# A change to a kernel

A Trainium2 kernel in Tile. Each change is traced through the code before it is run; then its result is given, and at the end why.

## The inputs

From the reference program:

~~~python
kernel_name = 'mk_rec_standalone_d1_rec_9f20fc'
def setup_inputs(seed: int = 0):
    np.random.seed(seed)
    _w = jnp.asarray
    def _rec_inputs():
        import jax
        import jax.numpy as jnp
        _rk = jax.random.key(seed)
        r_sparse_embedding = -9.29491e-06 + 0.100016 * jax.random.normal(jax.random.fold_in(_rk, 1), (1024, 39, 64), jnp.float32)
        return r_sparse_embedding
    r_sparse_embedding = _rec_inputs()
    def _L0_rec_setup():
        import jax, jax.numpy as jnp
        import numpy as np
        B, F, E = (2048, 39, 64)
        HID = [64, 64, 64]
        def _cin_layer(Xk, X0, W, b):
            O = W.shape[0]
            Hk, Fdim = (Xk.shape[1], X0.shape[1])
            Wr = W.reshape(O, Hk, Fdim)
            return jnp.einsum('bhe,bfe,ohf->boe', Xk, X0, Wr) + b[None, :, None]
        key = jax.random.key(seed)
        ks = jax.random.split(key, 10)
        x = jax.random.normal(ks[0], (B, F, E), dtype=jnp.float32) * 0.1
        in0, in12 = (F * F, F * HID[0])
        W0 = jax.random.normal(ks[1], (HID[0], in0), dtype=jnp.float32) * 0.02
        b0 = jnp.zeros((HID[0],), dtype=jnp.float32)
        W1 = jax.random.normal(ks[2], (HID[1], in12), dtype=jnp.float32) * 0.02
        b1 = jnp.zeros((HID[1],), dtype=jnp.float32)
        W2 = jax.random.normal(ks[3], (HID[2], in12), dtype=jnp.float32) * 0.02
        b2 = jnp.zeros((HID[2],), dtype=jnp.float32)
        fc_w = jax.random.normal(ks[4], (1, sum(HID)), dtype=jnp.float32) * 0.05
        fc_b = jnp.zeros((1,), dtype=jnp.float32)
        return {'sparse_embedding': x, 'W0': W0, 'b0': b0, 'W1': W1, 'b1': b1, 'W2': W2, 'b2': b2, 'fc_w': fc_w, 'fc_b': fc_b}
    _L0_rec_all = _L0_rec_setup()
    _L0_rec_in = {k: v for k, v in _L0_rec_all.items() if k in ('W0', 'b0', 'W1', 'b1', 'W2', 'b2', 'fc_w', 'fc_b', )}
    del _L0_rec_all
    return {
        "r_sparse_embedding": r_sparse_embedding,
        "L0_rec_W0": _L0_rec_in["W0"],
        "L0_rec_b0": _L0_rec_in["b0"],
        "L0_rec_W1": _L0_rec_in["W1"],
        "L0_rec_b1": _L0_rec_in["b1"],
        "L0_rec_W2": _L0_rec_in["W2"],
        "L0_rec_b2": _L0_rec_in["b2"],
        "L0_rec_fc_w": _L0_rec_in["fc_w"],
        "L0_rec_fc_b": _L0_rec_in["fc_b"],
    }
~~~

## The kernel

This version passes the check below.

~~~python
from contextlib import ExitStack
from itertools import zip_longest
import concourse.bass as bass
import concourse.tile as tile
from concourse import mybir
from concourse._compat import with_exitstack
F32 = mybir.dt.float32
I32 = mybir.dt.int32
AF = mybir.ActivationFunctionType
ALU = mybir.AluOpType
AX = mybir.AxisListType
B, F, E, H = 1024, 39, 64, 64
FH = F * H
FT = F + 1
NG = 3
K = NG * F
NX = 128 - K
NT = 5
STEP = (0, 2, 2, 3, 1)
BASE = (0, 35, 11, 1, 17)
OFFSET = (0, 1, 3, 2, -1)
ONLY = 9
PAIRS = ((0, 1), (0, 2), (3, 1), (3, 2), (0, 4), (3, 4))
NPAIR = len(PAIRS)
SQUARE = 32
NCHUNK = NPAIR + 2
MM = 512
SUB = 1024
BLK = 2048
NA = 10
NQ = NA // 2
NW = 3
NF = F // NW
BB = BLK // E
SB = SUB // E
NBLK = B // BB
NTAB = 3
NY = 3
TILES = 4
ROWS = 128 // TILES
NPART = NBLK // 2
WHOLE = (0, 1, NPART - 1)
SHIFT = (0, 1, 2, 3, 7, 11, 15, 19)
NK, NG5 = 4, 5
REST = F - ROWS
LEFT = len(SHIFT)
RIGHT = LEFT + 1
NSLOT = RIGHT + NG5
ODD = NK * NG5 + NK
LINEAR = ODD + 1
NTURN = (LINEAR + TILES) // TILES
YB = B // 4
U_STEPS = ((10, -29), (20, -8), (23, -2), (25, -36), (28, 32))
V_STEPS = ((0, -3), (20, 6), (25, 33), (28, -35), (31, -39))
def label(i, row):
    if row < K:
        return (row % F + BASE[i] + STEP[i] * (row // F)) % F
    e = row - K
    if i == NT - 1 and e < ONLY:
        return F
    return 3 * e + (e >= ONLY) + (e > ONLY) + OFFSET[i]
def small_labels(r):
    u = 4 + r + 2 * min(r, 23) + sum(by for at, by in U_STEPS if r >= at)
    return u, u + sum(by for at, by in V_STEPS if r >= at)
def split(labels, taken):
    rows = []
    for row, ab in enumerate(labels):
        key = tuple(sorted(ab))
        if key not in taken:
            taken.add(key)
            rows.append((row, *ab))
    runs = []
    while rows:
        n = 1
        if len(rows) > 1:
            by = [y - x for x, y in zip(rows[0], rows[1])]
            kind = (rows[0][1] == rows[0][2], rows[0][2] == F)
            while (
                n < len(rows)
                and by[0] == 1
                and by[1] > 0
                and by[2] == (0 if kind[1] else by[1])
                and [y - x for x, y in zip(rows[n - 1], rows[n])] == by
                and (rows[n][1] == rows[n][2], rows[n][2] == F) == kind
            ):
                n += 1
        row, p, q = rows[0]
        runs.append((row, n, p, q, by[1] if n > 1 else 1, by[2] if n > 1 else 1))
        rows = rows[n:]
    return runs
_taken = set()
RUNS = [
    split([(label(i, row), label(k, row)) for row in range(128)], _taken) for i, k in PAIRS
]
RUNS.append(split([small_labels(r) for r in range(SQUARE)], _taken))
RUNS.append(split([(small_labels(r)[0], F) for r in range(SQUARE)], _taken))
assert _taken == {(a, b) for a in range(F) for b in range(a, FT)}
assert max(2 * s + b for s, b in zip(STEP, BASE)) <= F
@with_exitstack
def cin_kernel(ctx: ExitStack, tc: tile.TileContext, x, w0t, b0, w1, b1, w2, b2, fc_w, fc_b, out):
    nc = tc.nc
    PSUM = bass.MemoryType.PSUM
    DRAM = bass.MemoryType.DRAM
    const = ctx.enter_context(tc.tile_pool(name="const", bufs=1))
    dram = ctx.enter_context(tc.tile_pool(name="dram", bufs=1, space=DRAM))
    prods = ctx.enter_context(tc.tile_pool(name="prods", bufs=4))
    psum = ctx.enter_context(tc.tile_pool(name="psum", bufs=8, space=PSUM))
    ctx.enter_context(tc.manual_schedule())
    xv = x.rearrange("b f e -> f b e")
    xd = [dram.tile([2 * FT, BLK], F32, name=f"xd{k}") for k in range(NTAB)]
    xh = [dram.tile([F, SUB], F32, name=f"xh{k}") for k in range(2)]
    def bank(name):
        return psum.tile([128, MM], F32, name=name, tag="po")
    def load(n, engine=nc.sync):
        first = n % 2 * FT
        engine.dma_start(
            xd[n // 2 % NTAB][first : first + F].rearrange("f (b e) -> f b e", e=E),
            xv[:, n * BB : (n + 1) * BB, :],
        )
    def behind(work, product):
        if product is not None:
            info = mybir.DependencyInfo(mybir.DependencyClass.Sync, mybir.DependencyReason.DATA)
            tc.add_manual_dep(work.ins, product.ins.name, info, reason="one transfer per product")
    def gather_rows(dst, table, k, product=None):
        work = nc.gpsimd.indirect_dma_start(
            dst, None, table, bass.IndirectOffsetOnAxis(ap=lists[:, k : k + 1], axis=0)
        )
        behind(work, product)
    def tiles_of(n):
        return rt[(n + (n // 2 == NPART - 1)) % 2]
    def roll(n, tiles=range(NT), product=None):
        for i in tiles:
            k = n % 2 * NT + i
            gather_rows(tiles_of(n)[:, i], xd[n // 2 % NTAB][: FT if k < NT else 2 * FT], k, product)
    def roll_small(n):
        table = xd[n // 2 % NTAB].rearrange("f (t c) -> (f t) c", c=SUB)
        for k, dst in enumerate((ut, vt)):
            gather_rows(dst[n // 2 % 2], table, 2 * NT + k)
    wa = const.tile([128, NCHUNK, 3 * H], F32, name="wa")
    columns = const.tile([128, 3], F32, name="columns")
    v2 = const.tile([128, 128], F32, name="v2")
    v2v = v2.rearrange("p (low s b) -> p low s b", s=2, b=32)
    twice = const.tile([128, H, 2], F32, name="twice")
    b2s = const.tile([H, 1], F32, name="b2s")
    b1s = const.tile([128, 1], F32, name="b1s")
    b0s = const.tile([128, 1], F32, name="b0s")
    fc0s = columns[:, 1:2]
    fcb = const.tile([NY * 32, 1], F32, name="fcb")
    wfin = const.tile([H + F, 1], F32, name="wfin")
    kfin = const.tile([NY * 32, 1], F32, name="kfin")
    lists = const.tile([128, 2 * NT + 2], I32, name="lists")
    seat = const.tile([128, 1], F32, name="seat")
    place = const.tile([128, 1], I32, name="place")
    narrow = const.tile([128, NSLOT], I32, name="narrow")
    shift_of = const.tile([128, NSLOT], F32, name="shift_of")
    rt = [const.tile([128, NT, BLK], F32, name=f"r{k}") for k in range(2)]
    ut = [const.tile([128, SUB], F32, name=f"u{k}") for k in range(2)]
    vt = [const.tile([128, SUB], F32, name=f"v{k}") for k in range(2)]
    ones = const.tile([16, 2, 128], F32, name="ones")
    ones1 = const.tile([16, 2, 128], F32, name="ones1")
    both = const.tile([128, F * FT], F32, name="both")
    pairs = const.tile([128, NCHUNK, 128], F32, name="pairs")
    unit = const.tile([128, 128], F32, name="unit")
    def product(n, c, cols=slice(0, BLK), p=None):
        if p is None:
            p = prods.tile([128, BLK], F32, name="p", tag="p")
        if c < NPAIR:
            i, k = PAIRS[c]
            r = tiles_of(n)
            nc.vector.tensor_tensor(p[:, cols], r[:, i, cols], r[:, k, cols], ALU.mult)
        else:
            nc.vector.tensor_tensor(p[:, 0:SUB], ut[n // 2 % 2], vt[n // 2 % 2], ALU.mult)
        return p
    prep = tc.tile_pool(name="prep", bufs=1)
    with prep as prep:
        w2s = prep.tile([128, FH // 2], F32, name="w2s")
        w1s = prep.tile([128, FH // 2], F32, name="w1s")
        w0s = prep.tile([NW * F, NF * H], F32, name="w0s")
        flat = prep.tile([128, 4, NA, 32], F32, name="flat")
        fcrow = prep.tile([1, 3 * H], F32, name="fcrow")
        fcrow2 = prep.tile([1, 2, H, 2], F32, name="fcrow2")
        fc2 = prep.tile([128, H], F32, name="fc2")
        warm = prep.tile([1, 1], F32, name="warm")
        apart = prep.tile([128, 128], I32, name="apart")
        shifts = prep.tile([128, 3, NT], F32, name="shifts")
        steps_at = prep.tile([128, 2, 5], F32, name="steps_at")
        steps_by = prep.tile([128, 2, 5], F32, name="steps_by")
        lane = prep.tile([128, 1], I32, name="lane")
        parity = prep.tile([128, 2], I32, name="parity")
        mask = prep.tile([128, 2], F32, name="mask")
        nc.vector.memset(ones, 1.0)
        nc.vector.memset(fc2, 0.0)
        nc.vector.memset(v2, 0.0)
        nc.vector.memset(warm, 0.0)
        nc.vector.memset(wfin[0:H], 1.0)
        nc.sync.dma_start(fcrow, fc_w)
        def load_half(k):
            nc.scalar.dma_start(
                xh[k].rearrange("f (b e) -> b f e", e=E), x[k * SB : (k + 1) * SB]
            )
        nc.scalar.dma_start(w2s, w2.rearrange("o (s n) -> (o s) n", s=2))
        load_half(0)
        nc.scalar.dma_start(w0s, w0t.rearrange("b (s a) h -> (b s) (a h)", s=NW))
        nc.scalar.dma_start(w1s, w1.rearrange("o (s n) -> (o s) n", s=2))
        load_half(1)
        nc.gpsimd.iota(place, pattern=[[0, 1]], base=0, channel_multiplier=1)
        nc.gpsimd.iota(apart, pattern=[[1, 128]], base=0, channel_multiplier=-1)
        nc.scalar.copy(warm, warm)
        nc.scalar.copy(
            pairs.rearrange("p c n -> p (c n)"),
            nc.const_aps.tensor(0.0, (128, NCHUNK * 128), F32),
        )
        pv = [bank("pv") for _ in range(2)]
        pt = [bank("pt") for _ in range(2)] + pv
        idle = bank("idle")
        pw = [bank("pw") for _ in range(2)]
        small = bank("small")
        def spin(n=1, cols=MM // 2):
            for _ in range(n):
                nc.tensor.matmul(
                    idle[:, 0:cols],
                    nc.const_aps.tensor(1.0, (128, 128), F32),
                    nc.const_aps.tensor(1.0, (128, cols), F32),
                    start=True,
                    stop=True,
                )
        spin(3)
        spin(1, MM // 4)
        tmp = prep.tile([128, 16], F32, name="tmp")
        wide = prep.tile([128, 5, NT], F32, name="wide")
        fields_of = prep.tile([128, NT], F32, name="fields_of")
        used = [0]
        def new():
            used[0] += 1
            return tmp[:, used[0] - 1 : used[0]]
        def step(x, at, by, out=None):
            out = new() if out is None else out
            nc.vector.tensor_scalar(out, x, at, by, ALU.is_ge, ALU.mult)
            return out
        def fused(out, x, scalar, y, op0, op1):
            nc.vector.scalar_tensor_tensor(out, x, scalar, y, op0, op1)
        row, j, f0, late, v, extra = (new() for _ in range(6))
        nc.vector.tensor_scalar(parity[:, 1:2], place, 1, None, ALU.bitwise_and)
        nc.gpsimd.tensor_copy(mask[:, 1:2], parity[:, 1:2])
        nc.gpsimd.tensor_scalar(mask[:, 0:1], mask[:, 1:2], -1.0, 1.0, ALU.mult, ALU.add)
        for i in range(NT):
            at = OFFSET[i] - 3 * K + (0 if i < NT - 1 else -F)
            for k, by in enumerate((STEP[i], BASE[i], at)):
                nc.gpsimd.memset(shifts[:, k, i : i + 1], float(by))
        for k, by in enumerate((*SHIFT, ROWS, *(ROWS + by for by in SHIFT[NK - 1 :]))):
            nc.gpsimd.memset(shift_of[:, k : k + 1], float(by))
        one = ones[0:1, 0, 0:1]
        def double(dst, src):
            for s in range(2):
                nc.gpsimd.tensor_copy(dst[:, :, s], src)
        def turn(dst, row):
            nc.tensor.matmul(dst, row, one, start=True, stop=True)
        def turn_row(h, at, row, k):
            turn(small[h : h + H, at : at + 1], row[:, k * H : k * H + H])
        def turn_twice(at, row, k):
            turn(small[:, at : at + 1], row[:, k].rearrange("p h s -> p (h s)"))
        double(fcrow2[:, 1], fcrow[:, 2 * H : 3 * H])
        double(fcrow2[:, 0], fcrow[:, H : 2 * H])
        for k, series in enumerate((U_STEPS, V_STEPS)):
            for i, (at, by) in enumerate(series):
                nc.gpsimd.memset(steps_at[:, k, i : i + 1], float(at))
                nc.gpsimd.memset(steps_by[:, k, i : i + 1], float(by))
        bothv = both.rearrange("p (a b) -> p a b", b=FT)
        nc.gpsimd.memset(bothv[0:H, :, F], 0.0)
        first = pw[1][:, MM - 1 : MM]
        turn(first, fcrow2[:, 1].rearrange("p h s -> p (h s)"))
        spin(1, MM // 4)
        nc.vector.tensor_copy(row, place)
        step(row, F, 1.0, j)
        step(row, K + ONLY, 1.0, late)
        fused(j, row, 2.0 * F, j, ALU.is_ge, ALU.add)
        fused(v, row, float(K + ONLY + 1), late, ALU.is_ge, ALU.add)
        step(row, K, 1.0, extra)
        fused(f0, j, -float(F), row, ALU.mult, ALU.add)
        fused(v, row, 3.0, v, ALU.mult, ALU.add)
        nc.vector.tensor_scalar(wide[:, 0], shifts[:, 1], f0, None, ALU.add)
        nc.vector.tensor_scalar(wide[:, 3], shifts[:, 2], v, None, ALU.add)
        fused(wide[:, 1], shifts[:, 0], j, wide[:, 0], ALU.mult, ALU.add)
        nc.vector.tensor_scalar(
            wide[:, 3, NT - 1 : NT], wide[:, 3, NT - 1 : NT], late, float(F), ALU.mult, ALU.add
        )
        step(wide[:, 1], F, -float(F), wide[:, 2])
        nc.vector.tensor_tensor(wide[:, 1], wide[:, 1], wide[:, 2], ALU.add)
        nc.vector.tensor_tensor(wide[:, 4], wide[:, 3], wide[:, 1], ALU.subtract)
        fused(fields_of, wide[:, 4], extra, wide[:, 1], ALU.mult, ALU.add)
        nc.vector.tensor_copy(lists[:, 0:NT], fields_of)
        nc.vector.tensor_scalar(lists[:, NT : 2 * NT], fields_of, float(FT), None, ALU.add)
        nc.vector.tensor_scalar(fc2[:, 0::32], mask, first, None, ALU.mult)
        def fill_ones(k, engine, src):
            engine.dma_start(xd[k][F::FT].rearrange("r (p c) -> p r c", c=128), src)
        fill_ones(0, nc.gpsimd, ones)
        nc.vector.tensor_scalar(unit, apart, 0, None, ALU.is_equal)
        for h in (0, H):
            rows = slice(h, h + H)
            nc.vector.tensor_copy(
                twice[rows], unit[rows, rows].unsqueeze(2).to_broadcast([H, H, 2])
            )
        r, most, far = (new() for _ in range(3))
        both_of = prep.tile([128, 2], F32, name="both_of")
        jumps = prep.tile([128, 2], F32, name="jumps")
        nc.vector.tensor_scalar(lane, place, SQUARE - 1, None, ALU.bitwise_and)
        nc.vector.tensor_copy(r, lane)
        step(row, 32.0, 1.0, seat)
        nc.vector.tensor_scalar(steps_at, steps_at, r, None, ALU.is_le)
        nc.vector.tensor_scalar(most, r, 23.0, 2.0, ALU.min, ALU.mult)
        halves = [slice(0, SUB), slice(SUB, BLK)]
        for k, cols in enumerate(halves):
            for i in range(4):
                gather_rows(rt[0][:, i, cols], xh[k], i)
                if k and i == 1:
                    load(1, nc.gpsimd)
        for k in (1, 0):
            nc.sync.dma_start(xd[0][0:F, halves[k]], xh[k])
        roll(0, (4,))
        blocks = prep.tile([128, 2, 320], F32, name="blocks")
        w2v = w2s.rearrange("p (h f) -> p h f", f=F)
        for k in range(2):
            for u in range(2):
                f0 = u * 19 + k * 10
                nc.tensor.matmul(
                    pv[k][H * u : H * u + H, 0:320],
                    fc2,
                    w2v[:, :, f0 : f0 + 10],
                    start=True,
                    stop=True,
                )
        turn_twice(6, fcrow2, 0)
        spin(1, 3 * MM // 8)
        def turn_w0(k):
            n = min(128, NF * H - k * 128)
            nc.tensor.transpose(
                pw[k // 4][0:n, k % 4 * NW * F : (k % 4 + 1) * NW * F],
                w0s[:, k * 128 : k * 128 + n],
                unit[0 : NW * F, 0 : NW * F],
            )
        for k in range(2):
            nc.vector.transpose(
                blocks[:, k].rearrange("p (f h) -> p f h", h=32),
                pv[k][:, 0:320].rearrange("p (h f) -> p f h", f=10),
            )
        nc.vector.tensor_scalar(v2v[:, 0, :, F - 32], mask, small[:, 6:7], None, ALU.mult)
        nc.vector.tensor_tensor(steps_at, steps_at, steps_by, ALU.mult)
        fused(seat, row, 96.0, seat, ALU.is_ge, ALU.add)
        step(row, 64.0, 2.0 * FT - 1.0, far)
        nc.vector.tensor_reduce(jumps, steps_at, AX.X, ALU.add)
        fused(most, r, 4.0, most, ALU.add, ALU.add)
        column = blocks.rearrange("h k (f j) -> h (k f) j", j=32)[:, :, 0]
        def spread_v2(u, lo, n):
            rows = slice(H * u, H * u + H)
            nc.tensor.matmul(
                pv[u][:, 0:n],
                twice[rows].rearrange("p h s -> p (h s)"),
                column[rows, lo : lo + n],
                start=True,
                stop=True,
            )
        spread_v2(0, 0, 20)
        spread_v2(1, 1, 19)
        for k in range(7):
            turn_w0(k)
        for u, at, low, lo, n in ((0, 0, 1, 0, 20), (1, 0, 1, 20, 12), (1, 12, 0, 0, 7)):
            nc.vector.tensor_tensor(
                v2v[:, low, :, lo : lo + n],
                pv[u][:, at : at + n].unsqueeze(1).to_broadcast([128, 2, n]),
                mask.unsqueeze(2).to_broadcast([128, 2, n]),
                ALU.mult,
            )
        both3 = both.rearrange("p (s a b) -> p s a b", s=NW, b=FT)
        for k, n in enumerate((8, 5)):
            for t in range(2):
                m = (n + 1 - t) // 2
                nc.scalar.copy(
                    both3[0:H, :, 8 * k + t : 8 * k + t + 2 * m - 1 : 2, 0:F],
                    pw[k][H * t : H * t + H, 0 : m * NW * F].rearrange(
                        "h (a b s) -> h s a b", b=F, s=NW
                    ),
                )
        nc.vector.tensor_tensor(seat, seat, far, ALU.add)
        nc.vector.tensor_tensor(both_of[:, 0:1], most, jumps[:, 0:1], ALU.add)
        nc.vector.tensor_tensor(both_of[:, 1:2], both_of[:, 0:1], jumps[:, 1:2], ALU.add)
        nc.vector.tensor_scalar(lists[:, 2 * NT :], both_of, 2.0, seat, ALU.mult, ALU.add)
        roll_small(0)
        roll(1)
        for h in (0, H):
            nc.gpsimd.dma_start(b0s[h : h + H], b0.rearrange("(h o) -> h o", o=1))
        nc.gpsimd.dma_start(b1s, b1.rearrange("(h o) -> h o", o=1).to_broadcast([H, 2]))
        nc.gpsimd.dma_start(b2s, b2.rearrange("(h o) -> h o", o=1))
        nc.gpsimd.dma_start(
            fcb, fc_b.rearrange("(p o) -> p o", o=1).to_broadcast([NY * 32, 1])
        )
        fill_ones(2, nc.gpsimd, ones)
        w1v = w1s.rearrange("o (h f) -> o h f", f=F)
        groups = [(k, min(NA * k, F - NA)) for k in range(4)]
        for k, a in groups:
            nc.tensor.matmul(
                pt[k][:, 0 : 32 * NA],
                v2,
                w1v[:, :, a : a + NA],
                start=True,
                stop=True,
            )
        for h in (0, H):
            turn_row(h, 1, fcrow, 0)
        turn_row(0, 2, fcrow, 2)
        spin(3)
        for k, a in groups:
            nc.vector.transpose(
                flat[:, k], pt[k][:, 0 : 32 * NA].rearrange("p (h f) -> p f h", f=NA)
            )
        for k, a in groups:
            new = NA * k - a
            rows = slice(NA * k, a + NA)
            copy = nc.scalar.copy if k < 3 else nc.vector.tensor_copy
            copy(bothv[H:128, rows, 0:32], flat[H:128, k, new:])
            if k > 1:
                first = slice(0, 3) if k == 2 else slice(k, k + 1)
                nc.scalar.copy(
                    bothv[H:128, NA * first.start : rows.stop, 32:FT].rearrange(
                        "h (k a) b -> h k a b", k=first.stop - first.start
                    ),
                    flat[0:H, first, new:, 0 : FT - 32],
                )
        first = [prods.tile([128, BLK], F32, name="p", tag="p") for _ in range(3)]
    def weight_rows(c, some=slice(None)):
        for at, n, a, b, sa, sb in RUNS[c][some]:
            out = pairs[:, c, at : at + n]
            def diagonal(p, q, sp, sq):
                at, by = p * FT + q, sp * FT + sq
                return both[:, at : at + by * (n - 1) + 1 : by]
            if b == F or a == b:
                nc.scalar.copy(out, diagonal(a, b, sa, sb))
            else:
                nc.vector.tensor_tensor(
                    out, diagonal(a, b, sa, sb), diagonal(b, a, sb, sa), ALU.add
                )
    def spread(c):
        for n in (SQUARE, 2 * SQUARE):
            nc.scalar.copy(pairs[:, c, n : 2 * n], pairs[:, c, 0:n])
    turned = []
    def weight_turn(c):
        place = len(turned) % 4 * 128
        if not place:
            tr = bank("tr")
        else:
            tr = turned[-1]
        turned.append(tr)
        nc.tensor.transpose(tr[:, place : place + 128], pairs[:, c], unit)
        nc.scalar.copy(wa[:, c, 0 : 2 * H], tr[:, place : place + 2 * H])
        nc.scalar.copy(wa[:, c, 2 * H :], tr[:, place : place + H])
    work = ctx.enter_context(tc.tile_pool(name="work", bufs=2))
    late = ctx.enter_context(tc.tile_pool(name="late", bufs=1))
    ready = ctx.enter_context(tc.tile_pool(name="ready", bufs=4))
    wc = late.tile([128, NTURN, 2 * H], F32, name="wc")
    wn = late.tile([128, TILES, NTURN, 2 * H], F32, name="wn")
    slot_of = late.tile([128, NSLOT], F32, name="slot_of")
    wrap_of = late.tile([128, NSLOT], F32, name="wrap_of")
    lane_of = late.tile([128, 1], I32, name="lane_of")
    scratch = late.tile([128, 4], F32, name="scratch")
    sums = const.tile([H + F, B], F32, name="sums")
    po, g = {}, {}
    def open_block(n):
        if n not in po:
            po[n] = [bank("po") for _ in range(BLK // MM)]
    def multiply(n, c, p, quarters=range(BLK // MM)):
        open_block(n)
        for m in quarters:
            side = m % 2 * H
            nc.tensor.matmul(
                po[n][m],
                wa[:, c, side : side + 2 * H],
                p[:, bass.ts(m, MM)],
                start=n % 2 == 0 and c == 0,
                stop=n % 2 == 1 and c == NPAIR - 1,
            )
    def join(n, p):
        open_block(n + 1)
        def tiles(t, side):
            rows = slice(SQUARE * t, SQUARE * t + SQUARE)
            return rows, po[n + t // 2][2 * t % 4 + side]
        for side in range(2):
            for t in range(4):
                for half in range(2):
                    rows, dst = tiles(t, side)
                    at = (side + half) * H
                    nc.tensor.matmul(
                        dst[half * H : half * H + H],
                        wa[rows, NPAIR, at : at + H],
                        p[rows, bass.ts(side, MM)],
                        start=t >= 2,
                        stop=t < 2 and half == side,
                    )
        for t in range(4):
            for side in range(2):
                rows, dst = tiles(t, side)
                half = (1 - side) * H
                nc.tensor.matmul(
                    dst[half : half + H],
                    wa[rows, NPAIR + 1, H : 2 * H],
                    ut[n // 2 % 2][rows, bass.ts(side, MM)],
                    start=False,
                    stop=t < 2,
                )
    flat_pairs = pairs.rearrange("p c n -> p (c n)")
    def slot_lists():
        i, k, last, back = (scratch[:, m : m + 1] for m in range(4))
        found = []
        def due(do, *args):
            found.append(lambda: do(*args))
        scalar, tensor = nc.vector.tensor_scalar, nc.vector.tensor_tensor
        fused = nc.vector.scalar_tensor_tensor
        due(scalar, lane_of, place, ROWS - 1, None, ALU.bitwise_and)
        due(nc.vector.tensor_copy, i, lane_of)
        due(scalar, k, i, float(REST), None, ALU.is_ge)
        for m in (2, 3):
            due(fused, k, i, float(m * REST), k, ALU.is_ge, ALU.add)
        due(scalar, last, i, float(4 * REST), None, ALU.is_ge)
        due(tensor, k, k, last, ALU.add)
        due(scalar, slot_of, shift_of, i, None, ALU.add)
        due(scalar, back, k, -float(REST), None, ALU.mult)
        due(fused, back, last, -float(F - REST + 3), back, ALU.mult, ALU.add)
        left, right = slot_of[:, LEFT:RIGHT], slot_of[:, RIGHT:]
        due(fused, left, k, 1.0 - REST, left, ALU.mult, ALU.add)
        due(scalar, right, right, back, None, ALU.add)
        due(scalar, wrap_of, slot_of, float(F), -float(F), ALU.is_ge, ALU.mult)
        due(tensor, slot_of, slot_of, wrap_of, ALU.add)
        due(fused, left, last, float(F), left, ALU.mult, ALU.max)
        due(scalar, narrow, slot_of, 2.0, seat, ALU.mult, ALU.add)
        return found
    def cells(a, b, *steps):
        one = both[:, a * FT + b : a * FT + b + 1]
        return bass.AP(one.tensor, one.offset, [list(one.ap[0]), *(list(s) for s in steps)])
    def part_rows():
        def add(out, a, b, *steps):
            return lambda: nc.vector.tensor_tensor(
                out,
                cells(a, b, *((da * FT + db, n) for da, db, n in steps)),
                cells(b, a, *((db * FT + da, n) for da, db, n in steps)),
                ALU.add,
            )
        def copy(out, a, b, *steps):
            return lambda: nc.scalar.copy(
                out, cells(a, b, *((da * FT + db, n) for da, db, n in steps))
            )
        found = []
        for j in range(NG5):
            out = flat_pairs[:, NK * j * ROWS : NK * (j + 1) * ROWS].rearrange(
                "p (k i) -> p k i", i=ROWS
            )
            b = SHIFT[NK - 1 + j]
            n = NK if j else NK - 1
            wrap = min(ROWS, F - b)
            found.append(add(out[:, 0:n, 0:wrap], 0, b, (1, 0, n), (1, 1, wrap)))
            if wrap < ROWS:
                found.append(add(out[:, 0:n, wrap:], wrap, 0, (1, 0, n), (1, 1, ROWS - wrap)))
            if not j:
                found.append(copy(out[:, n], b, b, (1, 1, ROWS)))
        out = flat_pairs[:, NK * NG5 * ROWS : LINEAR * ROWS].rearrange("p (j i) -> p j i", i=ROWS)
        for k in range(NK):
            at = REST * k
            runs = [(0, REST - k), (REST - k, REST)] if k else [(0, REST)]
            for lo, hi in runs:
                a = (ROWS + k + lo) % F
                found.append(
                    add(out[:, 1:, at + lo : at + hi], a, lo, (0, NK, NG5 - 1), (1, 1, hi - lo))
                )
        edge = F - ROWS - SHIFT[NK - 1]
        rest = out[:, 0, 0 : NK * REST].rearrange("p (k t) -> p k t", t=REST)
        n = NK - 1
        found.append(add(rest[:, 0:n, 0:edge], ROWS, F - edge, (1, 0, n), (1, 1, edge)))
        for k in range(n):
            ends = sorted({edge, max(edge, REST - k), REST})
            for lo, hi in zip(ends, ends[1:]):
                found.append(
                    add(rest[:, k, lo:hi], (ROWS + k + lo) % F, lo - edge, (1, 1, hi - lo))
                )
        found.append(copy(rest[:, n, 0:edge], F - edge, F - edge, (1, 1, edge)))
        found.append(copy(rest[:, n, edge:], 0, 0, (1, 1, REST - edge)))
        found.append(copy(out[:, :, NK * REST :], 0, F, (NK, 0, NG5), (1, 0, ROWS - NK * REST)))
        n = NG5 * (ROWS - NK * REST)
        at = LINEAR * ROWS + n - SHIFT[NK]
        found.append(copy(flat_pairs[:, at : at + F - n], n, F, (1, 0, F - n)))
        zeros = flat_pairs[:, LINEAR * ROWS : at]
        found.append(
            lambda: nc.scalar.copy(
                zeros, nc.const_aps.tensor(0.0, (128, zeros.shape[1]), F32)
            )
        )
        return found
    def part_turns(k):
        n = 2 * k - 1
        open_block(n)
        for q in range(NTURN):
            at = q % 4 * 128
            nc.tensor.transpose(po[n][q // 4][:, at : at + 128], pairs[:, q], unit)
        for q in range(0, NTURN, 4):
            n = min(4, NTURN - q)
            nc.scalar.copy(
                wc[:, q : q + n],
                po[2 * k - 1][q // 4][:, 0 : n * 128].rearrange("p (q h) -> p q h", q=n),
            )
        for u in range(TILES):
            for s in range(TILES):
                if s != u:
                    nc.sync.dma_start(
                        wn[ROWS * s : ROWS * s + ROWS, u], wc[ROWS * u : ROWS * u + ROWS]
                    )
    def slot(k, j):
        alone = {6: ut[0], 7: vt[0], LEFT: ut[1], RIGHT + NK: vt[1]}
        if j in alone:
            return alone[j]
        at = j if j < 6 else 6 + j - RIGHT
        return rt[k % 2].rearrange("p i c -> p (i c)")[:, bass.ts(at, SUB)]
    def slots(k, first, n, side):
        at = 0 if first == 0 else 6
        wide = rt[k % 2].rearrange("p i c -> p (i c)")[:, at * SUB : (at + n) * SUB]
        return wide.rearrange("p (k c) -> p k c", c=SUB)[:, :, bass.ts(side, MM)]
    def gather_slots(k, *which, product=None):
        table = xd[k % NTAB].rearrange("f (t c) -> (f t) c", c=SUB)
        for j in which:
            work = nc.gpsimd.indirect_dma_start(
                slot(k, j),
                None,
                table,
                bass.IndirectOffsetOnAxis(ap=narrow[:, j : j + 1], axis=0),
            )
            behind(work, product)
    def part_product(k, group, side):
        p = prods.tile([128, BLK], F32, name="p", tag="p")
        if group == "odd":
            done = nc.vector.tensor_tensor(
                p[:, 0:SUB], slot(k, LEFT), slot(k, RIGHT + NK), ALU.mult
            )
            return p, [(ODD, 0), (ODD, 1)], done
        one = NK - 1 + group if group < NG5 else LEFT
        many = 0 if group < NG5 else RIGHT
        done = nc.vector.tensor_tensor(
            p.rearrange("p (k c) -> p k c", k=NK),
            slots(k, many, NK, side),
            slot(k, one)[:, bass.ts(side, MM)].unsqueeze(1).to_broadcast([128, NK, MM]),
            ALU.mult,
        )
        return p, [(NK * group + j, side) for j in range(NK)], done
    opened = set()
    def open_part(k, side):
        if 2 * k + side not in po:
            po[2 * k + side] = [bank("po") for _ in range(TILES)]
    def weights(c, s):
        q, u = c // TILES, c % TILES
        rows = slice(ROWS * s, ROWS * s + ROWS)
        return wc[rows, q] if s == u else wn[rows, u, q]
    def part_multiply(k, units, p, last):
        for u, (c, side) in enumerate(units):
            open_part(k, side)
            begin = (k, side) not in opened
            opened.add((k, side))
            for s in range(TILES):
                rows = slice(ROWS * s, ROWS * s + ROWS)
                for half in range(2):
                    kind = (s + side + half) % 2 * H
                    nc.tensor.matmul(
                        po[2 * k + side][s][half * H : half * H + H],
                        weights(c, s)[:, kind : kind + H],
                        p[rows, bass.ts(u, MM)],
                        start=begin,
                        stop=last and u == len(units) - 1,
                    )
    def part_linear(k):
        for s in range(TILES):
            rows = slice(ROWS * s, ROWS * s + ROWS)
            for side in range(2):
                half = (1 - (s + side) % 2) * H
                nc.tensor.matmul(
                    po[2 * k + side][s][half : half + H],
                    weights(LINEAR, s)[:, H : 2 * H],
                    slot(k, NK)[rows, bass.ts(side, MM)],
                    start=False,
                    stop=False,
                )
    def part_fields(k):
        for side in range(2):
            for b in range(2):
                if side:
                    gt = ready.tile([H + F, SUB], F32, name="g", tag="g")
                else:
                    gt = spare[b]
                g[k, side, b] = gt
                rows = xd[k % NTAB][b * FT : b * FT + F]
                nc.sync.dma_start(
                    gt[H : H + F].rearrange("p (h c) -> p h c", h=2),
                    rows.rearrange("f (h s c) -> f h s c", s=2, c=MM)[:, :, side],
                )
    def part_finish(k, side):
        z = [work.tile([128, MM], F32, name="z", tag="z") for _ in range(2)]
        then = [
            finish_bank(2 * k + side, s, (s + side) % 2, z[s // 2], g[k, side, s // 2], s % 2)
            for s in range(TILES)
        ]
        for do in then:
            do()
    def part_sum(k, side, b):
        at = 2 * k * BB + b * BB
        nc.vector.tensor_reduce(
            sums[:, at : at + BB].rearrange("p (h s b) -> p h s b", h=2, s=2)[:, :, side],
            g[k, side, b].rearrange("p (h b e) -> p h b e", h=2, e=E),
            AX.X,
            ALU.add,
        )
    def fields(n):
        g[n] = []
        for m in range(BLK // SUB):
            gt = ready.tile([H + F, SUB], F32, name="g", tag="g")
            nc.scalar.copy(gt[H : H + F], tiles_of(n)[0:F, 0, bass.ts(m, SUB)])
            g[n].append(gt)
    def finish_bank(n, m, odd, z, gt, place):
        one, other = slice(odd * H, odd * H + H), slice(H - odd * H, 2 * H - odd * H)
        nc.scalar.activation(z[one], po[n][m][other], AF.Identity, bias=fc0s[other])
        at = bass.ts(place, MM)
        return lambda: nc.vector.scalar_tensor_tensor(
            gt[0:H, at], po[n][m][one], b0s[one], z[one], ALU.add, ALU.mult
        )
    def finish(n, sum_too=True):
        z = [work.tile([128, MM], F32, name="z", tag="z") for _ in range(BLK // SUB)]
        then = [
            finish_bank(n, m, m % 2, z[m // 2], g[n][m // 2], m % 2) for m in range(BLK // MM)
        ]
        def join_up(k):
            for m in (2 * k, 2 * k + 1):
                then[m]()
        parts = [lambda: join_up(0), lambda: join_up(1)]
        if sum_too:
            parts += [lambda: sum_up(n, 0), lambda: sum_up(n, 1)]
        return parts
    def sum_up(n, m):
        b_at = n * BB + m * SB
        nc.vector.tensor_reduce(
            sums[:, b_at : b_at + SB],
            g[n][m].rearrange("p (b e) -> p b e", e=E),
            AX.X,
            ALU.add,
        )
    def finish_quarter(n, m):
        z = work.tile([128, MM], F32, name="z", tag="z")
        finish_bank(n, m, m % 2, z, g[n][m // 2], m % 2)()
        b_at = n * BB + m * MM // E
        nc.vector.tensor_reduce(
            sums[:, b_at : b_at + MM // E],
            g[n][m // 2][:, bass.ts(m % 2, MM)].rearrange("p (b e) -> p b e", e=E),
            AX.X,
            ALU.add,
        )
    def last_weights(pk):
        for low, at, n in ((1, 0, 32), (0, 32, F - 32)):
            nc.tensor.matmul(
                pk[at : at + n, 0:1], v2v[:, low, 0, 0:n], b1s, start=True, stop=True
            )
        fc1 = v2v[:, 0, 0, F - 32 : FT - 32]
        total = pk[0 : NY * 32, 1:2]
        nc.tensor.matmul(total, b1s.to_broadcast([128, NY * 32]), fc1, start=True, stop=False)
        nc.tensor.matmul(
            total, b2s.to_broadcast([H, NY * 32]), columns[0:H, 2:3], start=False, stop=True
        )
        nc.scalar.copy(wfin[H : H + F], pk[0:F, 0:1])
        nc.scalar.activation(kfin, total, AF.Identity, bias=fcb, scale=float(E))
    AHEAD = 4
    TAIL = 2
    def whole_steps(k):
        n = 2 * k
        return [(n, c) for c in range(NPAIR + 1)] + [(n + 1, c) for c in range(NPAIR)]
    PART = (
        *((0, 0), (1, 0), (0, 1), (1, 1), (2, 0), (2, 1), (3, 0), (3, 1), ("odd", 0)),
        *((4, 0), (5, 0), (4, 1), (5, 1)),
    )
    steps = []
    for k in range(NPART):
        steps += whole_steps(k) if k in WHOLE else [(k, *t) for t in PART]
    over = {at: s[0] for at, s in enumerate(steps) if len(s) == 2 and s[1] == NPAIR - s[0] % 2}
    where = {s: at for at, s in enumerate(steps)}
    spare = [flat_pairs[0 : H + F], both[0 : H + F, 0:SUB]]
    NEXT = (
        *((j,) for j in (*range(6), RIGHT, 6, RIGHT + NK, RIGHT + 1)),
        *((RIGHT + 2, RIGHT + 3), (7,), (LEFT,)),
    )
    first_part = WHOLE[-2] + 1
    last_part = WHOLE[-1] - 1
    p = {}
    for k, (n, c) in enumerate(steps[:3]):
        p[n, c] = first[k]
        if not k:
            weight_rows(c)
        if not k:
            weight_turn(c)
            spin()
        if k < 2:
            for m in range(2):
                product(n, c, slice(m * MM, (m + 1) * MM), p[n, c])
                if not m:
                    weight_rows(steps[k + 1][1])
        else:
            product(n, c, halves[0], p[n, c])
    nc.scalar.copy(columns[0:H, 1:3], small[0:H, 1:3])
    nc.scalar.copy(fc0s[H:128], small[H:128, 1:2])
    for at, (n, c) in enumerate(steps[:3]):
        if at < 2:
            weight_rows(steps[3][1], slice(6 * at, 6 + 6 * at))
        product(n, c, halves[1], p[n, c])
    weight_rows(steps[4][1])
    n, c = steps[3]
    p[n, c] = product(n, c, halves[0])
    product(n, c, halves[1], p[n, c])
    for k, (n, c) in enumerate(steps[:3]):
        multiply(n, c, p[n, c], (0,))
        if k < 2:
            weight_turn(steps[k + 1][1])
        multiply(n, c, p[n, c], (1,))
    units_of = {}
    sums_due = []
    rows_due = []
    ends = []
    rolls_due = []
    def whole_step(at, n, c):
        if at == NPAIR - 1:
            nc.scalar.copy(ones1, ones)
            fill_ones(1, nc.sync, ones1)
            for k in (2, 3):
                load(k)
        if (n, c) in ((0, NPAIR - 1), (2, 0)):
            load(2 * n + 4 - n // 2 * 2)
            load(2 * n + 5 - n // 2 * 2)
        quarters = range(BLK // MM)
        if at < 3:
            quarters = quarters[2:]
        if at < NPAIR and at > 1:
            multiply(n, c, p[n, c], quarters[:1])
            weight_turn(steps[at + 1][1])
            quarters = quarters[1:]
            if at == NPAIR - 1:
                multiply(n, c, p[n, c], quarters[:2])
                weight_turn(NPAIR + 1)
                quarters = quarters[2:]
        if (n, c) == (2, NPAIR - 1):
            multiply(n, c, p[n, c], quarters[:2])
            quarters = quarters[2:]
            part_turns(first_part)
        if c == NPAIR:
            join(n, p.pop((n, c)))
            if n == 2:
                gather_slots(first_part, LEFT, RIGHT + NK, 7, *range(RIGHT, RIGHT + NK))
        else:
            multiply(n, c, p.pop((n, c)), quarters)
        if not at:
            fields(0)
        if at == NPAIR - 2:
            weight_rows(NPAIR + 1)
            for k in (NPAIR, NPAIR + 1):
                spread(k)
        if at == NK:
            for pair in zip_longest(slot_lists(), part_rows()):
                rows_due.extend(do for do in pair if do)
    def part_step(k, group, side):
        step = k, group, side
        tail = group == NG5
        part_multiply(k, units_of.pop(step), p.pop(step), tail)
        if (group, side) == (0, 1):
            part_linear(k)
        if tail:
            part_finish(k, side)
            sums_due.extend((k, side, b) for b in range(2))
    def make(at):
        step = steps[at]
        if len(step) == 2:
            n, c = step
            if NK < at <= NPAIR:
                weight_rows(c)
            p[n, c] = product(n, c)
            if c == NPAIR - 1 and n < 2:
                rolls_due.append(lambda: roll(n + 2))
                if not n:
                    rolls_due.append(lambda: roll_small(2))
            if (n, c) == (2, NPAIR - 1):
                rolls_due.append(lambda: gather_slots(first_part, *range(7)))
            return
        p[step], units_of[step], done = part_product(*step)
        k, at = step[0], PART.index(step[1:])
        if k < last_part:
            gather_slots(k + 1, *NEXT[at], product=done)
        elif at < NT:
            roll(2 * NPART - 2, (at,), done)
        elif at == len(PART) - 1:
            roll(2 * NPART - 1)
            roll_small(2 * NPART - 2)
    for at, step in enumerate(steps[:-TAIL]):
        if len(step) == 2:
            whole_step(at, *step)
        else:
            part_step(*step)
        joint = at in over and len(steps[at + 1]) == 3
        if joint:
            for do in finish(over[at], False):
                do()
            sums_due.extend((over[at], m) for m in range(2))
        if at - 1 in over and len(step) == 2:
            fields(over[at - 1] + 1)
            ends.extend(finish(over[at - 1]))
        for do in rows_due[:12]:
            do()
        del rows_due[:12]
        if at + AHEAD < len(steps):
            make(at + AHEAD)
        for do in ends[:1]:
            do()
        del ends[:1]
        while at > NK and rolls_due:
            rolls_due.pop(0)()
        room = 1 if len(step) == 2 else 2 if step[1:] in ((0, 0), (0, 1)) else 0
        while sums_due and not joint and room:
            room -= 1
            due = sums_due.pop(0)
            if len(due) == 2:
                sum_up(*due)
            else:
                part_sum(*due)
            if not sums_due and len(step) == 2:
                fields(step[0])
        if len(step) == 3 and step[1:] == (2, 1):
            part_fields(step[0])
        k = step[0] if len(step) == 3 else step[0] // 2
        if step == (3, 1) or len(step) == 3 and step[1:] == (2, 1) and k + 3 < NPART:
            load(2 * k + 6)
            load(2 * k + 7)
    for m in range(BLK // MM):
        for n, c in steps[-TAIL:]:
            multiply(n, c, p[n, c], (m,))
        finish_quarter(NBLK - 1, m)
    last_weights(bank("pk"))
    y = const.tile([NY * 32, YB], F32, name="y")
    yl = const.tile([1, YB], F32, name="yl")
    outv = out.rearrange("(t b) o -> t (b o)", b=YB)
    done = YB - MM // E
    py = bank("py")
    for t in range(NY):
        nc.tensor.matmul(
            py[32 * t : 32 * t + 32, 0:YB],
            wfin.to_broadcast([H + F, 32]),
            sums[:, t * YB : t * YB + YB],
            start=True,
            stop=True,
        )
    nc.scalar.activation(y, py[0 : NY * 32, 0:YB], AF.Identity, bias=kfin)
    nc.sync.dma_start(outv[0:NY], y[0 : NY * 32 : 32])
    for lo, hi in ((0, done), (done, YB)):
        py = bank("py")[0:1, 0 : hi - lo]
        nc.tensor.matmul(
            py, wfin, sums[:, NY * YB + lo : NY * YB + hi], start=True, stop=True
        )
        if hi < YB:
            nc.scalar.activation(yl[:, lo:hi], py, AF.Identity, bias=kfin[0:1])
        else:
            nc.vector.tensor_scalar(yl[:, lo:hi], py, kfin[0:1], None, ALU.add)
    nc.scalar.dma_start(outv[NY : NY + 1], yl)
def kernel(
    r_sparse_embedding,
    L0_rec_W0,
    L0_rec_b0,
    L0_rec_W1,
    L0_rec_b1,
    L0_rec_W2,
    L0_rec_b2,
    L0_rec_fc_w,
    L0_rec_fc_b,
):
    import numpy as np
    import concourse.bacc as bacc
    from concourse.bass_utils import run_bass_kernel_spmd
    ins = {
        "x": r_sparse_embedding,
        "w0t": np.asarray(L0_rec_W0).reshape(H, F, F).transpose(2, 1, 0),
        "b0": L0_rec_b0,
        "w1": L0_rec_W1,
        "b1": L0_rec_b1,
        "w2": L0_rec_W2,
        "b2": L0_rec_b2,
        "fc_w": L0_rec_fc_w,
        "fc_b": L0_rec_fc_b,
    }
    nc = bacc.Bacc("TRN2", target_bir_lowering=False, num_devices=1)
    arrays, args = {}, []
    for name, a in ins.items():
        a = np.ascontiguousarray(a)
        arrays[f"in_{name}"] = a
        args.append(
            nc.dram_tensor(f"in_{name}", a.shape, mybir.dt.from_np(a.dtype), kind="ExternalInput").ap()
        )
    args.append(nc.dram_tensor("out_y", (B, 1), F32, kind="ExternalOutput").ap())
    with tile.TileContext(nc) as tc:
        cin_kernel(tc, *args)
    r = run_bass_kernel_spmd(nc, [arrays], core_ids=[0])
    return r.results[0]["out_y"]
~~~

## The check

Each version is built for the chip and then run in the instruction-level simulator with its race detector on. The run must end, and the outputs must be finite and agree with the reference within bounds. A version can fail by a data race, a semaphore race, a deadlock, NaN or inf, wrong values, a read of memory that it has not written, or a refusal by the build. The simulator fills memory that was never written with NaN and refuses most reads of bytes that still belong to an earlier tile. Tile gives a tile its slot at its first write; tiles of one tag take their slots in the order in which the code first writes them, while other ready work may be reordered; a deadlock over slots is found when the kernel is built. The race detector takes semaphore waits and drains, with what follows from them, as order. Queue order serves between TensorE's matmuls and transposes, except in the row-tile case below; on another engine it does not order a compute instruction's write after an earlier compute instruction's read, whatever the distance. It also counts as data races, when nothing orders them, two engines on one PSUM bank and 32-partition quadrant, reads included; two matmuls from different row tiles of one tiling mode into one bank and quadrant; and two Pool instructions in which different Q7 cores both read or both write the same 16 partitions, the cores being counted from each operand's start partition. A wait on an engine's compute instruction covers its earlier compute instructions. Most reads of SBUF or PSUM bytes last written under another tensor's name are refused, padding included.

## Change 1, to the kernel above

~~~diff
--- before.py
+++ after.py
@@ -23,6 +23,7 @@
 PAIRS = ((0, 1), (0, 2), (3, 1), (3, 2), (0, 4), (3, 4))
 NPAIR = len(PAIRS)
 SQUARE = 32
+LATE = 2
 NCHUNK = NPAIR + 2
 MM = 512
 SUB = 1024
@@ -469,6 +470,11 @@
     def multiply(n, c, p, quarters=range(BLK // MM)):
         open_block(n)
         for m in quarters:
+            if n == NBLK - 1 and m >= LATE:
+                if m == LATE:
+                    for kind in (1, 0):
+                        multiply_late(c, p, kind)
+                continue
             side = m % 2 * H
             nc.tensor.matmul(
                 po[n][m],
@@ -477,8 +483,20 @@
                 start=n % 2 == 0 and c == 0,
                 stop=n % 2 == 1 and c == NPAIR - 1,
             )
+    def late_half(kind, s):
+        return po[NBLK - 1][LATE + kind][s * H : s * H + H]
+    def multiply_late(c, p, kind):
+        for s in range(2):
+            nc.tensor.matmul(
+                late_half(kind, s),
+                wa[:, c, kind * H : kind * H + H],
+                p[:, bass.ts(LATE + s, MM)],
+                start=False,
+                stop=c == NPAIR - 1,
+            )
     def join(n, p):
         open_block(n + 1)
+        behind = n == NBLK - 2
         def tiles(t, side):
             rows = slice(SQUARE * t, SQUARE * t + SQUARE)
             return rows, po[n + t // 2][2 * t % 4 + side]
@@ -487,6 +505,15 @@
                 for half in range(2):
                     rows, dst = tiles(t, side)
                     at = (side + half) * H
+                    if behind and t == 3:
+                        nc.tensor.matmul(
+                            late_half(side, half),
+                            wa[rows, NPAIR, side * H : side * H + H],
+                            p[rows, bass.ts(half, MM)],
+                            start=True,
+                            stop=False,
+                        )
+                        continue
                     nc.tensor.matmul(
                         dst[half * H : half * H + H],
                         wa[rows, NPAIR, at : at + H],
@@ -499,7 +526,7 @@
                 rows, dst = tiles(t, side)
                 half = (1 - side) * H
                 nc.tensor.matmul(
-                    dst[half : half + H],
+                    late_half(1, side) if behind and t == 3 else dst[half : half + H],
                     wa[rows, NPAIR + 1, H : 2 * H],
                     ut[n // 2 % 2][rows, bass.ts(side, MM)],
                     start=False,
@@ -932,15 +959,35 @@
         if step == (3, 1) or len(step) == 3 and step[1:] == (2, 1) and k + 3 < NPART:
             load(2 * k + 6)
             load(2 * k + 7)
-    for m in range(BLK // MM):
+    last = NBLK - 1
+    for m in range(LATE):
         for n, c in steps[-TAIL:]:
             multiply(n, c, p[n, c], (m,))
-        finish_quarter(NBLK - 1, m)
+        finish_quarter(last, m)
+    at = last * BB + SB
+    fields_only = slice(H, H + F)
+    nc.vector.tensor_reduce(
+        sums[fields_only, at : at + SB],
+        g[last][1][fields_only].rearrange("p (b e) -> p b e", e=E),
+        AX.X,
+        ALU.add,
+    )
+    for kind in (1, 0):
+        for n, c in steps[-TAIL:]:
+            multiply_late(c, p[n, c], kind)
+    z = work.tile([128, MM], F32, name="z", tag="z")
+    both_g = work.tile([128, MM], F32, name="z", tag="z")
+    both_sums = const.tile([128, MM // E], F32, name="both_sums")
+    nc.scalar.activation(z, po[last][LATE + 1], AF.Identity, bias=fc0s)
+    nc.vector.scalar_tensor_tensor(both_g, po[last][LATE], b0s, z, ALU.add, ALU.mult)
+    nc.vector.tensor_reduce(
+        both_sums, both_g.rearrange("p (b e) -> p b e", e=E), AX.X, ALU.add
+    )
     last_weights(bank("pk"))
     y = const.tile([NY * 32, YB], F32, name="y")
     yl = const.tile([1, YB], F32, name="yl")
     outv = out.rearrange("(t b) o -> t (b o)", b=YB)
-    done = YB - MM // E
+    done = YB - SB
     py = bank("py")
     for t in range(NY):
         nc.tensor.matmul(
@@ -952,15 +999,23 @@
         )
     nc.scalar.activation(y, py[0 : NY * 32, 0:YB], AF.Identity, bias=kfin)
     nc.sync.dma_start(outv[0:NY], y[0 : NY * 32 : 32])
-    for lo, hi in ((0, done), (done, YB)):
-        py = bank("py")[0:1, 0 : hi - lo]
+    py = bank("py")[0:1, 0:done]
+    nc.tensor.matmul(py, wfin, sums[:, NY * YB : NY * YB + done], start=True, stop=True)
+    nc.scalar.activation(yl[:, 0:done], py, AF.Identity, bias=kfin[0:1])
+    py = bank("py")[0:1, 0:SB]
+    nc.tensor.matmul(
+        py, wfin[H : H + F], sums[H : H + F, NY * YB + done :], start=True, stop=False
+    )
+    for side in range(2):
+        rows = slice(side * H, side * H + H)
         nc.tensor.matmul(
-            py, wfin, sums[:, NY * YB + lo : NY * YB + hi], start=True, stop=True
-        )
-        if hi < YB:
-            nc.scalar.activation(yl[:, lo:hi], py, AF.Identity, bias=kfin[0:1])
-        else:
-            nc.vector.tensor_scalar(yl[:, lo:hi], py, kfin[0:1], None, ALU.add)
+            py[:, side * (MM // E) : (side + 1) * (MM // E)],
+            nc.const_aps.tensor(1.0, (128, 1), F32)[rows],
+            both_sums[rows],
+            start=False,
+            stop=True,
+        )
+    nc.vector.tensor_scalar(yl[:, done:], py, kfin[0:1], None, ALU.add)
     nc.scalar.dma_start(outv[NY : NY + 1], yl)
 def kernel(
     r_sparse_embedding,
~~~

### Trace

1. The diff, hunk by hunk.
- `LATE = 2`, a new constant.
- `multiply`: for n = 31 (`NBLK` = 32), quarters 2 and 3 go through `multiply_late`, into banks `po[31][2]` and `po[31][3]`.
- `late_half(kind, s)` is bank `2 + kind`, partitions `64s..64s+63`. `multiply_late` writes `wa` kind columns times `p` quarter `2 + s`.
- `join`: for n = 30, t = 3, both the pair matmuls and the linear matmul are redirected to `late_half`.
- Tail: `finish_quarter` runs for m = 0, 1 only. A fields-only reduce goes into `sums[64:103, 1008:1024]`. Two `z` tiles and the new `both_sums` are added.
- Output: `done` = 240, and the last 16 outputs are summed in one `py` bank by three matmuls.

2. Layout. `weight_turn` fills `wa[:, c]` as [A | B | A], with A in columns 0:64 and B in 64:128. In the old layout an even bank holds A above B and an odd bank B above A. `finish_bank` with odd = 0 computes `(A + b0) * (B + fc0)`. In the new layout bank 2 holds A (quarter 2 on partitions 0:64, quarter 3 on 64:128) and bank 3 holds B likewise. `z = po[31][3] + fc0s` and `both_g = (po[31][2] + b0s) * z` give the same formula. `b0s` is loaded on both halves by `for h in (0, H)`. `fc0s` is written on 0:64 by the copy of `columns[0:H, 1:3]` and on 64:128 by the next copy. Both full-height operands are written.

3. `join(30)`. Rows of t = 2 and 3 belong to block 31. In the old code t = 3 wrote `po[31][2 + side]` from `p[96:128, ts(side)]`, so `p` half s is quarter 2 + s. In the new code `late_half(side, half)` receives kind `side` times `p` half `half`:
- (0,0): bank 2, partitions 0:64, A, quarter 2.
- (0,1): bank 2, partitions 64:128, A, quarter 3.
- (1,0) and (1,1): bank 3, B, quarters 2 and 3.
This matches step 2. Does the second `start=True` in a bank erase the first? The Trainium skill, page "PSUM — Partial Sum Buffer", states that a first matmul clears the written-bits only on the quadrants it writes. Half 0 covers quadrants 0–1 and half 1 covers quadrants 2–3, so the two groups are independent. Row tile t = 3 alone writes banks 2 and 3 inside `join`, and t = 2 keeps banks 0 and 1.

4. Linear term. In the old code side 0 wrote the even bank at partitions 64:128 (B) and side 1 wrote the odd bank at 0:64 (B). In the new code `late_half(1, side)` is bank 3, half `side`, fed by `ut[96:128, ts(side)]`. That is B of quarter 2 + side, with `start=False` after the start of step 3, from the same row tile. The term lands correctly.

5. Accumulation over c. `steps[:-TAIL]` reaches (31, 0) to (31, 3), each with quarters 0..3. At m = 2 both kinds are issued, and m = 3 hits `continue`. The tail adds c = 4 and 5 for both kinds, so all six chunks reach both banks, with `stop` at c = 5. These matmuls contract over 128 rows into 64 columns, a different tiling mode from the 32-row matmuls of `join`. They are full-row matmuls, so queue order serves among them. `p[31,4]` and `p[31,5]` are not popped and remain live.

6. Fields reduce. `at` = 31·32 + 16 = 1008. `g[31][1][64:103]` is written by `fields(31)`, called in the step after `join(30)` through `fields(over[at - 1] + 1)`. Rows 0:64 of `g[31][1]` are now never written, and nothing reads them. `sums[0:64, 1008:1024]` also stays unwritten. Its possible readers are the NY loop (columns 0:768), the `done` matmul (768:1008, covered by `finish_quarter` up to 992 + 16 = 1008) and the fields matmul (rows 64:103 only). None of them touches the hole.

7. Slots. Tag `z` has 2 slots. `finish_quarter` uses one per call and releases it after its vector instruction. `z` and `both_g` must be live together, which needs exactly two slots, and the earlier holders release without depending on them. `both_sums` adds 32 bytes per partition. The PSUM bank count is unchanged: `pk` and three `py`. The ScalarE read of bank 3 and the VectorE read of bank 2 are on different banks. The vector instruction has one PSUM tensor input, and all its operands start at partition 0.

8. The final `py`, shape [1, 16], one bank, quadrant 0. Three matmuls write it:
- M1: `wfin[64:103]` by `sums[64:103, 1008:1024]`, 39 rows from partition 64, one output column, free size 16, `start=True`.
- M2 (side 0): ones[0:64] by `both_sums[0:64]`, 64 rows from partition 0, into `py[:, 0:8]`.
- M3 (side 1): ones[64:128] by `both_sums[64:128]`, 64 rows from partition 64, into `py[:, 8:16]`.
By the written-bits the values are right: M1 sets the bits on columns 0:16, so M2 and M3 would add the quarter 2 and quarter 3 sums. `wfin[0:H]` was 1.0, so the ones operand is equivalent.

9. Are these three matmuls ordered? The Trainium skill, page "TensorE: Matmul & The Clock Gate", states that the row tile follows the start partition of the operands and that matmuls in distinct row groups run concurrently. M2 sits in row tile 0 and M3 in row tile 64. Both are 64 rows by one column, so they share one tiling mode. Both write partition 0 of the same bank. The page "PSUM — Partial Sum Buffer" states that different row tiles may not access one bank together and that software has to synchronise them. The check counts this pair as a data race, and queue order does not serve across these two row tiles.

10. Is there a wait between M2 and M3 that closes it? They are adjacent on TensorE. Both read `both_sums`, written by one reduce. The wait on that reduce comes before M2 and says nothing about the completion of M2. M2 and M3 write disjoint columns of `py`. Tile gives two TensorE instructions in one bank of one tile queue order only. No `add_manual_dep` names them, and no other engine touches `py` until the `tensor_scalar` after M3. The pair is unordered. M1 (start partition 64, 39 rows) against M2 (start partition 0) is a second pair across row tiles, on overlapping columns 0:8. The reduce that M2 waits on does not depend on M1, so that wait does not order them either.

11. Weighing. Layout, written-bits, coverage of `sums`, bias operands and slots all close in steps 2–7. The operands of step 8 start at partitions 0 and 64, which are legal tile positions, so a refusal by the build is not indicated by the printed lines. A fault that remains is M2 and M3, and M1 and M2 ahead of them: different row tiles writing one bank and quadrant with no wait. It is present on every schedule. The forecast is a data race at the final `py` bank.

Verdict before the run: it fails with a data race (chance of passing: 14 in 100).

### Result

The version failed with a data race.

~~~text
PsumBankConflict: PSUM bank conflict (core 0): PE WRITE(py_7769) and the earlier PE WRITE(py_7769) both use PSUM bank 6, partitions 0-31, and nothing orders them: the earlier instruction is PE instruction #5588 and engine PE is only synchronized with PE instructions through #5583. PSUM collision: two Tensor Engine matmuls from different row tiles (stationary operands at SBUF partitions 64 and 0, tiling mode 64x32) write the same PSUM bank quadrant (partitions 0-0 and 0-0) without ordering. The PE array runs different row tiles of one tiling mode concurrently; on trn2 this is NRT error 1004 (PSUM_COLLISION) at 4 or more fp32 columns per matmul and silently wrong sums at 1-2 columns.
Prior Instruction I-7770 :  PE Matmult wait:S[DVE_49]>=554 out=[dt.float32@py_7769_set:[[512, 1], [1, 16]]] in=[dt.float32@sums_367_set+66544:[[1024, 39], [1, 16]], dt.float32@wfin_81_set+64:[[1, 39], [1, 1]]] start_tensor_calc=True stop_tensor_calc=False tile_size=(64, 32) tile_position=(64, 0) 
Current Instruction I-7771 :  PE Matmult wait:S[DVE_49]>=556 out=[dt.float32@py_7769_set:[[512, 1], [1, 8]]] in=[dt.float32@both_sums_7747_set:[[8, 64], [1, 8]], dt.float32@const-float32-1.0_set:[[1, 64], [1, 1]]] start_tensor_calc=False stop_tensor_calc=True tile_size=(64, 32) tile_position=(0, 0) 
~~~

## Trying a fix

Step 10 found this as its second pair: prior I-7770 is M1 at `tile_position=(64, 0)`, current I-7771 is M2 at `(0, 0)`, both in `py_7769`. Steps 9 and 10 name M2 against M3 too. One 128-row matmul over a block-diagonal `both_sums` removes both pairs.

~~~diff
--- before.py
+++ after.py
@@ -978,10 +978,16 @@
     z = work.tile([128, MM], F32, name="z", tag="z")
     both_g = work.tile([128, MM], F32, name="z", tag="z")
-    both_sums = const.tile([128, MM // E], F32, name="both_sums")
+    both_sums = const.tile([128, SB], F32, name="both_sums")
+    nc.vector.memset(both_sums, 0.0)
     nc.scalar.activation(z, po[last][LATE + 1], AF.Identity, bias=fc0s)
     nc.vector.scalar_tensor_tensor(both_g, po[last][LATE], b0s, z, ALU.add, ALU.mult)
-    nc.vector.tensor_reduce(
-        both_sums, both_g.rearrange("p (b e) -> p b e", e=E), AX.X, ALU.add
-    )
+    for side in range(2):
+        rows = slice(side * H, side * H + H)
+        nc.vector.tensor_reduce(
+            both_sums[rows, side * (MM // E) : (side + 1) * (MM // E)],
+            both_g[rows].rearrange("p (b e) -> p b e", e=E),
+            AX.X,
+            ALU.add,
+        )
     last_weights(bank("pk"))
     y = const.tile([NY * 32, YB], F32, name="y")
@@ -1007,13 +1013,7 @@
         py, wfin[H : H + F], sums[H : H + F, NY * YB + done :], start=True, stop=False
     )
-    for side in range(2):
-        rows = slice(side * H, side * H + H)
-        nc.tensor.matmul(
-            py[:, side * (MM // E) : (side + 1) * (MM // E)],
-            nc.const_aps.tensor(1.0, (128, 1), F32)[rows],
-            both_sums[rows],
-            start=False,
-            stop=True,
-        )
+    nc.tensor.matmul(
+        py, nc.const_aps.tensor(1.0, (128, 1), F32), both_sums, start=False, stop=True
+    )
     nc.vector.tensor_scalar(yl[:, done:], py, kfin[0:1], None, ALU.add)
     nc.scalar.dma_start(outv[NY : NY + 1], yl)
~~~

M1 keeps its 64-row tile, while the replacement spans all 128 rows, a different tiling mode, so queue order serves; `join` followed by `multiply` already mixes modes this way in one bank. The zeros keep each half out of the other's eight columns, so the sums stay right. `both_sums` grows by 32 bytes per partition, which fits easily. The remaining risk is a fault behind the first at the last output instructions, which seems small. Chance of passing: 91 in 100.

The patched version passed the check.

The pass confirms that the 39-row matmul and the 128-row matmul may share the last `py` bank in queue order, and that the zeros keep the two halves apart; the patched version was not run on a chip. It cures the fault: no two row tiles of one tiling mode are left there. It gives up the single full-height reduce for a memset and two half-height reduces, and keeps the rest of the change.

## Why change 1 failed

The rule is in the message, and the Trainium skill, page "PSUM — Partial Sum Buffer", agrees: different row tiles of one tiling mode may not write one bank and quadrant together, and software must order them. That page measured error 1004 at four or more fp32 columns, and these matmuls have 16 and 8, so a run on a chip can be in error too. For the last 256 outputs the earlier kernel used one 103-row matmul per bank.

The trace in hindsight. Steps 9 and 10 decided it. They led with M2 against M3; the message reports the pair that step 10 listed second, M1 against M2, which is issued first. Step 9 established the shared mode only for M2 and M3; the result settles that M1 runs in that mode too, and that the overlap on columns 0:8 earned no wait. Step 11's expectation that the build accepts these operands held. M2 against M3 was not reported, and the patched version lacks it.

To carry over. When a change splits one matmul into several that contract over different partition ranges, list each one's operand start partition, row count and output bank and quadrant, in issue order. Any two from different row tiles of one tiling mode (39 rows ran as 64) in one bank and quadrant conflict unless something orders them, even within one accumulation group; separate PSUM tiles, one full-height matmul, or a wait or an explicit drain between them cures it.
